# A change to a kernel

A Trainium2 kernel in raw Bass. Each change is traced through the code before it is run; then its result is given, and at the end why.

## The inputs

From the reference program:

~~~python
kernel_name = 'mk_decoder_postln_d1_seqx_r4_9bbc1a'
~~~

The reference program's inputs, by name, type and shape:

~~~text
x: float32 [8, 256, 512]
ctx_512: float32 [8, 256, 128]
L0_attn_Wq: float32 [512, 512]
L0_attn_Wk: float32 [512, 128]
L0_attn_Wv: float32 [512, 128]
L0_attn_Wo: float32 [512, 512]
L0_xattn_Wq: float32 [512, 512]
L0_xattn_Wkv_expand: float32 [1024, 128]
L0_xattn_Wout: float32 [512, 512]
L0_ffn_amp_w: float32 [512, 512]
L0_ffn_amp_b: float32 [512]
L0_ffn_ph_w: float32 [512, 512]
L0_ffn_ph_b: float32 [512]
L0_ffn_ent_w: float32 [2, 512, 2048]
L0_ffn_ent_b: float32 [2, 2048]
L0_ffn_ent_pw: float32 [2, 2048, 512]
L0_ffn_ent_pb: float32 [2, 512]
L0_ffn_path_w: float32 [2, 2, 512, 512]
L0_ffn_path_b: float32 [2, 2, 512]
L0_ffn_phase: float32 [2, 2, 512]
L0_ffn_ln3_g: float32 [2, 512]
L0_ffn_ln3_b: float32 [2, 512]
L0_ffn_ln4_g: float32 [2, 512]
L0_ffn_ln4_b: float32 [2, 512]
~~~

## The kernel

This version passes the check below. Parts that the changes do not touch are left out, as marked.

~~~python
from contextlib import ExitStack
import concourse.bass as bass
from concourse import mybir
F32 = mybir.dt.float32
F32R = mybir.dt.float32r
BF16 = mybir.dt.bfloat16
ALU = mybir.AluOpType
ACT = mybir.ActivationFunctionType
AX = mybir.AxisListType
P = 128
B, S, D = 8, 256, 512
L = 128
NH, HD = 16, 32
NKV = 4
KT = D // P
TT = S // P
# ... lines 17 to 21 left out
BT = 4
# ... lines 23 to 30 left out
KV = NKV * HD
OFF_K = 0
OFF_V = OFF_K + KT * KV
OFF_Q = OFF_V + KT * KV
OFF_WO = OFF_Q + KT * D
W_ATT = OFF_WO + KT * D
OFF_CKV, OFF_CQ, OFF_COUT = 0, OFF_Q, OFF_WO
# ... lines 38 to 41 left out
class Plan:
    def __init__(self, full, drained, s_hi=None):
        self.full, self.drained = full + [s_hi], drained + [None]
        self.base = [1] * len(self.full)
        self.count = [0] * len(self.full)
        self.per = [0] * len(self.full)
        self.at = {}
        self.ring = 0
    def after(self, it=0):
        p = Plan(self.full[:-1], self.drained[:-1], self.full[-1])
# ... lines 52 to 55 left out
        self.per = list(self.count)
# ... lines 57 to 59 left out
        self.at[name] = (bank, self.count[bank])
    def take_hi(self, name):
        self.take(("hi", name), len(self.full) - 1)
    def bank(self, name):
        return self.at[name][0]
    def value(self, it, name):
        bank, k = self.at[name]
        return it * self.per[bank] + (self.base[bank] + k)
    def begin(self, eng):
        for sem in self.full + self.drained:
            if sem is not None:
                eng.sem_inc(sem, 1)
class Banks:
    def __init__(self, eng, plan, it):
        self.eng, self.plan, self.it = eng, plan, it
    def wait_free(self, name):
        self.eng.wait_ge(self.plan.drained[self.plan.bank(name)], self.plan.value(self.it, name) - 1)
    def wait_full(self, name):
        self.eng.wait_ge(self.plan.full[self.plan.bank(name)], self.plan.value(self.it, name))
    def wait_hi(self, name):
        self.wait_full(("hi", name))
    def wait_drained(self, name):
        self.eng.wait_ge(self.plan.drained[self.plan.bank(name)], self.plan.value(self.it, name))
    def filled(self, name, ins):
        ins.then_inc(self.plan.full[self.plan.bank(name)], 1)
    def drain(self, name, ins):
        ins.then_inc(self.plan.drained[self.plan.bank(name)], 1)
def wait_alone(eng, sem, value, s_passed):
    eng.wait_ge(sem, value)
    eng.sem_inc(s_passed, 1)
def split_products(t, out, lhs, rhs, kts, first=True, last=True):
# ... lines 91 to 95 left out
def build(nc, A):
    with ExitStack() as whole:
        def sem(name):
            return whole.enter_context(nc.semaphore(name))
        def sb(ctx, name, shape, dt=F32):
            return ctx.enter_context(nc.sbuf_tensor(name, shape, dt))
        banks = [whole.enter_context(nc.psum_tensor(f"bank{i}", [P, 512], F32)) for i in range(8)]
# ... lines 103 to 107 left out
        s_const, s_passed = sem("s_const"), sem("s_passed")
        with ExitStack() as ctx:
            attention_phase(nc, ctx, sb, sem, A, banks, zone, zone_raw, xb0, ident, s_const, s_passed)
        with ExitStack() as ctx:
            ffn_phase(nc, ctx, sb, sem, A, banks, zone, xb0, ident, s_passed)
class Turn:
    def __init__(self, before, own, after, base, r=None, stride=0):
        self.before, self.own, self.after = before, own, after
        self.base, self.r, self.stride = base, r, stride
        self.par = base % 2
        self.unit, self.units = 0, 0
    def lin(self, per, off=0):
        const = per * self.base + off
        return const if self.r is None else self.r * (per * self.stride) + const
    def groups(self, first, per=1, off=0):
        return self.lin(per * NG, per * (first + 1) + off)
    def steps(self):
        return NG if self.own else 2
    def copied_by_scalar(self):
        return (0,) if self.own == "self" else (0, 1)
    def scored(self, i):
        return self.own is not None
    def turned(self, i):
        return i > 0 if self.before is None else (self.own is not None or i == 0)
    def closed(self, i):
        return i > 1 if self.before is None else (self.own is not None or i < 2)
    def group_kind(self, i):
        return self.own if i >= 0 else self.before
    def fillers(self, i):
        own, after = self.own, self.after
# ... lines 138 to 154 stand in the diff
            out[0] += [U, U, ("cq", 2), U]
            if wo == "wo":
                out[1] += [U, ("cq", 3), U, ("wo", 0), ("cv", 0), ("cv", 1), ("x1t", 0), U, ("x1t", 1)]
                out[2] += [U, ("wo", 1), ("ck", 0), U, ("cq", 0)]
                out[3] += [U, U, ("cq", 1), ("ck", 1)]
            else:
                out[1] += [U, ("cq", 3), U, ("cv", 0), ("cv", 1), ("x1t", 0), ("x1t", 1)]
                out[2] += [U, ("wout", 0), ("ck", 0), U, ("cq", 0)]
                out[3] += [U, ("wout", 1), U, ("cq", 1), ("ck", 1)]
        elif own == "cross":
# ... lines 165 to 171 left out
        n = self.unit
        for j, slot in enumerate(out):
            told = []
            for name in slot:
                if name != U:
                    told.append(name)
                    continue
                told.append(("fu", n))
                row = {1: n // 4 * 2 + 3, 3: n // 4 * 2 + 4}.get(n % 4, NL * ET)
                if row < NL * ET:
                    told.append(("sp", row))
                n += 1
# ... lines 184 to 241 stand in the diff
    RR = 3
    raw = sb(ctx, "raw", [P, RR, 2, D])
    GR = 2 * RR
    gate_raw = raw[:, :, :, :].rearrange("p k z d -> p (k z) d")
    xT_raw = raw[:, 1, :, :].rearrange("p z (k s) -> p (z k) s", s=S)
    bias_sum = sb(ctx, "bias_sum", [P, D])
# ... lines 248 to 250 left out
    xT = sb(ctx, "xT", [P, 2, 2, KT, S], F32R)
    ctx_raw = sb(ctx, "ctx_raw", [P, S])
    ctxT = sb(ctx, "ctxT", [P, 2, S], F32R)
    stage = sb(ctx, "stage", [P, HG, 2, S], F32R)
    kstage = sb(ctx, "kstage", [P, 2, 2 * S], F32R)
    K3 = 3 * HD
    q3 = sb(ctx, "q3", [P, NG, HG, S], F32R)
    k3 = sb(ctx, "k3", [P, NG // 2, HG, 2, S], F32R)
    sv = sb(ctx, "sv", [P, 2, TT, KV])
    bias_sums = [bias_sum[:, :], sv[:, :, :, :].rearrange("p b t k -> p (b t k)")]
    cv = sb(ctx, "cv", [P, TT, D])
    PW = S // 2 + S
    UNITS = "ABC"
# ... lines 264 to 269 left out
    rT = sb(ctx, "rT", [P, 2, S])
# ... lines 271 to 278 left out
    mask = sb(ctx, "mask", [P, S])
# ... lines 280 to 288 left out
    s_xT, s_ctx, s_x, s_x1 = sem("s_xT"), sem("s_ctx"), sem("s_x"), sem("s_x1")
    s_xo = sem("s_xo")
    s_x0, s_xh, s_xs = sem("s_x0"), sem("s_xh"), sem("s_xs")
    s_ch, s_cs = sem("s_ch"), sem("s_cs")
    s_qst = [sem(f"s_qst{i}") for i in range(HG)]
    s_kst = sem("s_kst")
    s_S, s_max, s_exp, s_T = sem("s_S"), sem("s_max"), sem("s_exp"), sem("s_T")
    s_cp = [sem(f"s_cp{u}") for u in "ABC"]
    s_rden, s_wide = sem("s_rden"), sem("s_wide_r")
    s_O, s_rT, s_o = sem("s_O"), sem("s_rT"), sem("s_o")
# ... lines 299 to 305 stand in the diff
        pr.count(pro.at, pro.hi_at, name)
    first = Turn(None, "self", "self", 0)
    selfs = [Turn("self", "self", "self", 1), Turn("self", "self", "self", 2)]
    last_self = Turn("self", "self", "cross", B - 1)
    first_cross = Turn("self", "cross", "cross", B)
    crosses = [Turn("cross", "cross", "cross", n) for n in range(B + 1, 2 * B - 1)]
    last_cross = Turn("cross", "cross", None, 2 * B - 1)
    flush = Turn("cross", None, None, 2 * B)
    ROUNDS = (B - 2) // 2
    unit_at, unit_turn = 0, {}
    for ts in ([first], selfs, [last_self], [first_cross], *([t] for t in crosses), [last_cross], [flush]):
        for t in ts:
            if len(ts) == 2:
                t.r, t.rounds, t.stride = 0, ROUNDS, 2
            t.unit = unit_at
            t.fillers(0)
            unit_at += t.units
            for i in range(t.steps()):
                unit_turn.update({name[1]: t for name in t.fillers(i) if name[0] == "fu"})
        pr.turn(ts)
    assert unit_at == 2 * ET * NL
    def every_turn(eng, body):
# ... lines 328 to 338 left out
    U = len(UNITS)
# ... lines 340 to 370 left out
    with nc.Block() as block:
        @block.sync
        def _(q):
            xT_of = A["xT"].rearrange("(k p) (b s) -> b p k s", p=P, b=B)
            ctx_of = A["ctxT"].rearrange("p (b s) -> b p s", b=B)
            x_of, x1_of, x2_of = (A[n].rearrange("b (t p) d -> b p t d", p=P) for n in ("x", "x1", "x2"))
            def load_weights(n):
                k = w_raw[n].shape[1] // A[n].shape[1]
                q.dma_start(w_raw[n].rearrange("p (k n) -> p k n", k=k), A[n].rearrange("(k p) n -> p k n", p=P)).then_inc(s_wraw[n], 16)
# ... lines 380 to 386 left out
            def load_row(row):
# ... lines 388 to 391 left out
                for z, n in enumerate(("ent_wT", "ent_pw")):
                    q.dma_start(raw[:, row % RR, z, :], A[n][l, kt * P:(kt + 1) * P, :]).then_inc(s_fraw[row % RR], 16)
            def load_gate(g):
# ... lines 395 to 400 left out
                q.dma_start(gate_raw[:, g % GR, :], A["gate_w"][w, c * P:(c + 1) * P, :]).then_inc(s_graw[g % GR], 16)
            def sum_out(t, n):
# ... lines 403 to 405 left out
                q.dma_start(A["fd"][l, 0][:, m, :], acc[:, m, :]).then_inc(s_fd[m], 16)
                if m == KT - 1:
                    wait_alone(q, s_fb, ET * (l + 1), s_passed)
                    q.dma_start(A["fd"][l, 0][:, KT, :], bias_sums[l]).then_inc(s_fd[KT], 16)
            def path_index(t):
                return t.par, (t.base // 2 if t.r is None else t.r + t.base // 2)
            def load_path(t):
                wait_alone(q, s_pst, t.lin(16), s_passed)
                l, k = path_index(t)
                q.dma_start(pair, A["path_w"][l][k]).then_inc(s_pw, 16)
            def store_path(t):
                wait_alone(q, s_pc, t.lin(1, 1), s_passed)
                l, k = path_index(t)
                q.dma_start(A["fd"][l, 1].rearrange("p k d -> k p d")[k], pair[:, 0, :]).then_inc(s_pst, 16)
            q.dma_start(xT_raw, xT_of[0]).then_inc(s_xT, 16)
            q.dma_start(wave16, A["phase"]).then_inc(s_phase, 16)
# ... lines 422 to 424 left out
            def store(t):
                wait_alone(q, s_norm, t.lin(TT), s_passed)
                to = x1_of[t.lin(1, -1)] if t.before == "self" else x2_of[t.lin(1, -1 - B)]
                q.dma_start(to, xres[:, :, :]).then_inc(s_xo, 16)
                wait_alone(q, s_xo, t.lin(16), s_passed)
            def stack_q(t, name, n):
# ... lines 431 to 433 left out
                if n.base > 0:
                    wait_alone(q, s_S, n.lin(U * NG, U * (i + 1 - NG)), s_passed)
                for row, part in enumerate((0, 1, 0)):
                    q.dma_start(q3[row:K3:3, i, :, :].bitcast(F32), stage[:, i, part, :].bitcast(F32)).then_inc(s_qst[i], 16)
            def stack_k(t, name, n):
# ... lines 439 to 441 left out
                if kind == "sk" and n.base > 1:
                    wait_alone(q, s_S, n.lin(U * NG, -U * NG), s_passed)
                if kind == "ck":
                    wait_alone(q, s_S, n.lin(U * NG, U * (2 * i + 2 - NG)), s_passed)
                for row, part in enumerate((0, 0, 1)):
                    rows = slice(row, K3, 3)
                    if kind == "sk":
                        q.dma_start(k3[rows, n.par, :, 1, :].bitcast(F32), kstage[:, part, 0:S].bitcast(F32)).then_inc(s_kst, 16)
# ... lines 450 to 453 left out
            def stack(t, name):
# ... lines 455 to 457 left out
                elif name[0] in ("sq", "cq"):
# ... lines 459 to 461 left out
            def body(t):
                if t is first:
                    wait_alone(q, s_xs, 1, s_passed)
                    q.dma_start(xT_raw, xT_of[1]).then_inc(s_xT, 16)
                if t is last_self:
# ... lines 467 to 470 left out
                if t in (first_cross, crosses[0]):
                    if t is first_cross:
                        pr.wait_full(q, last_self, ("x1t", TT - 1))
                        q.sem_inc(s_passed, 1)
                    else:
                        wait_alone(q, s_wlo, C_OUTPUTS, s_passed)
                    q.dma_start(x1b[:, :, :], x1_of[t.lin(1, 1 - B)]).then_inc(s_x1, 16)
                if t.own == "cross" and t.after == "cross":
# ... lines 479 to 487 stand in the diff
                    if i == 0 and t is first:
                        load_weights("w_o")
                        q.dma_start(ctx_raw[:, :], ctx_of[0]).then_inc(s_ctx, 16)
                        q.dma_start(eb[:, :].rearrange("p (l k) -> p l k", l=NL), A["ent_b"].rearrange("l p k -> p l k")).then_inc(s_eb, 16)
                        wait_alone(q, s_mod, MOD_LINKS, s_passed)
                        q.dma_start(A["mod"].rearrange("(n p) -> n p", p=P), wave16).then_inc(s_modst, 16)
                    if i == 1 and t is first:
                        wait_alone(q, s_modst, 16, s_passed)
                        q.dma_start(modb, A["mod"].partition_broadcast(P).rearrange("p (n d) -> p n d", d=D)).then_inc(s_modb, 16)
                        q.dma_start(pair, A["path_w"][0][0]).then_inc(s_pw, 16)
                    if i == 2 and t is first:
                        load_piece(0)
                        load_piece(1)
                        q.dma_start(acc[:, :, :], A["path_b"].rearrange("l w d -> (l w d)").partition_broadcast(P).rearrange("p (n d) -> p n d", d=D)).then_inc(s_pb, 16)
                    if i == 1 and t.own == "self" and t.after == "self" and t is not first:
                        load_path(t)
                    if t is last_self and i == 0:
# ... lines 505 to 508 left out
                    if t is last_self and i == 1:
                        for l in range(NL):
                            wait_alone(q, s_pbm, 2 * l + 2, s_passed)
                            q.dma_start(A["fd"][l, 1][:, KT, :], acc[:, NP * l, :]).then_inc(s_pbst, 16)
                        wait_alone(q, s_xs, B, s_passed)
                        for row in range(RR - 1):
                            load_row(row)
                    if t is first_cross and i in (1, 2):
                        if i == 1:
                            pr.wait_full(q, t, ("x1t", TT - 1))
# ... lines 519 to 521 left out
                    if t in crosses[:-1] and i == 2:
                        pr.wait_full(q, t, ("x1t", TT - 1))
                        q.sem_inc(s_passed, 1)
                        q.dma_start(x1b[:, :, :], x1_of[t.lin(1, 2 - B)]).then_inc(s_x1, 16)
# ... lines 526 to 528 left out
                    if t is last_cross and i == 1:
                        for m in range(KT):
                            wait_alone(q, s_fd[m], 16 * NL, s_passed)
                        q.dma_start(acc[:, :, :], A["x2"].rearrange("(n b) (t p) d -> n p (b t) d", p=P, b=BT // TT)[0]).then_inc(s_xb0, 16)
                for i in range(t.steps()):
                    for name in t.fillers(i):
                        if name[0] == "sp":
                            if name[1] == 0:
                                store_path(t)
                                wait_alone(q, s_pst, 16 * B, s_passed)
# ... lines 539 to 555 left out
        def _(g):
# ... lines 557 to 564 left out
            def split(hi, lo, raw, s_h, s_l, n, parts=1):
# ... lines 566 to 573 left out
            HALF = D // 2
            halves = (slice(0, HALF), slice(HALF, D))
            def body(t):
# ... lines 577 to 581 left out
                def split_output(i):
                    n = t.groups(i)
                    wait_alone(g, s_o, n, s_passed)
                    par = t.par if i >= 0 else 1 - t.par
                    split(oT[:, par, 0, i % NG, :], oT[:, par, 1, i % NG, :], o32[:, i % 2, :], s_oh, s_os, n)
                def split_x():
                    wait_alone(g, s_xT, t.lin(16, 32), s_passed)
                    split(xT[:, 1 - t.par, 0, :, :], xT[:, 1 - t.par, 1, :, :], xT_raw, s_xh, s_xs, t.lin(1, 1), parts=KT)
                def split_ctx():
# ... lines 591 to 593 left out
                    wait_alone(g, s_ctx, t.lin(16, 32 - 16 * B), s_passed)
# ... lines 595 to 608 left out
                def gate_lo(n):
                    g.wait_ge(s_ghi, n + 1)
                    for k in range(2):
                        at, of = slice(n * D + k * HALF, n * D + (k + 1) * HALF), halves[k]
                        ins = g.tensor_tensor(gates[:, 1, at], gate_raw[:, n % GR, of], gates[:, 0, at].bitcast(F32), ALU.subtract)
                    ins.then_inc(s_glo, 1)
                def path():
                    n = t.lin(1)
                    wait_alone(g, s_pw, t.lin(16, 16), s_passed)
                    if t is first:
                        g.wait_ge(s_modb, 16)
                    for w in range(NP):
                        for c in halves:
                            ins = g.tensor_tensor(pair[:, w, c], pair[:, w, c], modb[:, NP * t.par + w, c], ALU.mult)
                    ins.then_inc(s_pm, 1)
                    wait_alone(g, s_pm, t.lin(1, 1), s_passed)
# ... lines 625 to 637 left out
                for i in range(t.steps()):
                    if t.turned(i):
                        copies(i - 1)
                    if t.closed(i):
                        split_output(i - 2)
                    if t.own == "self" and i == (2 if t is last_self else 3):
# ... lines 644 to 650 stand in the diff
                            rstd_of(name)
                        elif name[0] == "sp":
                            row_lo(name[1])
                        elif name[0] == "gs":
                            gate_lo(name[1])
                    if i == 1 and t.after == "cross":
# ... lines 657 to 659 left out
        def _(s):
            def weights(first, last):
                for n in range(first, last):
# ... lines 663 to 665 left out
                    else:
                        m = n - OUTPUTS
                        off, (src, s_home, value) = CROSS_PIECES[m][2], piece_home(m)
                        s.wait_ge(s_home, value)
                    s.activation(W[:, 0, off:off + D], src, ACT.Copy).then_inc(s_whi, 1)
            def hi(t, name, out, scale=1.0):
                pr.wait_full(s, t, name)
                src = pr.tile(t, name, banks)[:, 0:512 if len(out.shape) == 3 else out.shape[1]]
                if len(out.shape) == 3:
                    src = src.rearrange("p (k s) -> p k s", k=KT)
                s.activation(out, src, ACT.Copy, scale=scale).then_inc(pr.s_hi, 1)
            def values(t, name, out):
                pr.wait_full(s, t, name)
                pr.drain(t, name, s.activation(out, pr.tile(t, name, banks)[:, 0:out.shape[1]], ACT.Copy))
            def projection(t, name):
                kind, i = name
                if kind in ("sq", "cq"):
                    uses = t.lin(LOADS, LOADS if i < 2 else 0)
# ... lines 684 to 686 left out
                elif kind == "sk":
                    if t.base >= 0:
                        s.wait_ge(s_kst, t.lin(LOADS, LOADS))
                    hi(t, name, kstage[:, 0, 0:S])
                elif kind == "ck":
                    s.wait_ge(s_kst, t.lin(2 * LOADS, LOADS * (B + i) - 2 * LOADS * (B - 1)))
# ... lines 693 to 700 stand in the diff
                    row_hi(i)
                elif kind == "gs":
                    if i == 0:
                        pr.wait_full(s, unit_turn[unit_at - 1], ("fu", unit_at - 1))
                    s.wait_ge(s_graw[i % GR], 16 * (i // GR + 1))
                    s.activation(gates[:, 0, i * D:(i + 1) * D], gate_raw[:, i % GR, :], ACT.Copy).then_inc(s_ghi, 1)
            def row_hi(row):
                if row == 0:
                    s.wait_ge(s_wlo, OUTPUTS)
                if row == 2:
                    s.wait_ge(s_wlo, OUTPUTS + PARKED)
                    s.wait_ge(s_pc, B)
# ... lines 713 to 716 left out
                s.activation(tiles[:, row % 4, 0, :, :], raw[:, row % RR, :, :], ACT.Copy).then_inc(s_fhi, 1)
            s.wait_ge(s_mod, MOD_LINKS - 1)
            s.activation(wave16, wave16, ACT.Sin).then_inc(s_sin, 1)
            s.wait_ge(s_xT, 16)
            s.activation(xT[:, 0, 0, :, :], xT_raw, ACT.Copy).then_inc(s_x0, 1)
            weights(0, QUERIES)
# ... lines 723 to 729 stand in the diff
                            s.wait_ge(s_T, t.groups(i - 2, U, u + 1))
                        s.wait_ge(s_max, t.groups(i - 1, U, u + 1))
                        heads = range(HG) if u == 0 else range(2 * (u - 1), 2 * u)
                        width, qt = (P, 0) if u == 0 else (S, 1)
                        for c, j in enumerate(heads):
                            ins = s.activation(prob[:, u, c * width:(c + 1) * width], banks[u][:, c * width:(c + 1) * width], ACT.Exp,
                                               scale=-1.0, bias=nmax[:, i % 2, qt, j:j + 1], accum_out=den[:, i % 2, qt, j:j + 1])
                        ins.then_inc(s_exp, 1)
                    def copy(u):
                        s.wait_ge(s_T, t.groups(i - 2, U, u + 1))
                        bank = banks[T_BANKS[(U * (i - 1) + u) % 2]]
                        if u == 0:
                            if t.closed(i):
                                s.wait_ge(s_O, t.groups(i - 2))
                            out, src = probT[:, :, 0:P], bank[:, :].rearrange("p (j q) -> p j q", j=HG)
                        else:
                            out, src = probT[:, 2 * (u - 1):2 * u, P:PW], bank[:, :].rearrange("p (j q) -> p j q", j=2)
                        s.activation(out, src, ACT.Copy).then_inc(s_cp[u], 1)
                    for u in range(U):
                        if u in t.copied_by_scalar() and t.turned(i):
# ... lines 750 to 761 stand in the diff
                    for name in t.fillers(i):
                        projection(t, name)
                    if t is first_cross and i == 2:
                        pr.wait_full(s, t, ("wo", TT - 1))
                    weights(*split_at(t, i, False))
            every_turn(s, body)
        @block.vector
        def _(v):
            def weights(first, last):
                for n in range(first, last):
# ... lines 772 to 777 left out
            def lo(t, name, hi, out, scale=1.0):
                pr.wait_hi(v, t, name)
                src = pr.tile(t, name, banks)[:, 0:512 if len(out.shape) == 3 else out.shape[1]]
                if len(out.shape) == 3:
                    src = src.rearrange("p (k s) -> p k s", k=KT)
                pr.drain(t, name, v.scalar_tensor_tensor(out, src, scale, hi.bitcast(F32), ALU.mult, ALU.subtract))
            def projection(t, name):
                kind, i = name
                if kind in ("sq", "cq"):
                    lo(t, name, stage[:, i, 0, :], stage[:, i, 1, :], SCALE)
                elif kind == "sk":
                    lo(t, name, kstage[:, 0, 0:S], kstage[:, 1, 0:S])
                elif kind == "ck":
                    lo(t, name, kstage[:, 0, :], kstage[:, 1, :])
# ... lines 792 to 797 stand in the diff
                    add_unit(t, name)
            def row_bias(row):
                l, kt = divmod(row, ET)
                if row == 0:
                    v.wait_ge(s_eb, 16)
# ... lines 803 to 810 left out
            def add_unit(t, name):
# ... lines 812 to 823 left out
                pr.drain(t, name, ins)
# ... lines 825 to 842 left out
            v.tensor_tensor(xT[:, 0, 1, :, :], xT_raw, xT[:, 0, 0, :, :].bitcast(F32), ALU.subtract).then_inc(s_xs, 1)
# ... lines 844 to 847 left out
            def body(t):
                def maxima(i, u):
                    wait_alone(v, s_S, t.groups(i - 1, U, u + 1), s_passed)
                    width, qt = (P, 0) if u == 0 else (S, 1)
                    for c, j in enumerate(range(HG) if u == 0 else range(2 * (u - 1), 2 * u)):
                        scored = banks[u][:, c * width:(c + 1) * width]
                        ins = v.tensor_tensor_reduce(scored, scored, mask[:, S - width:S], scale=-1.0, scalar=3e38, op0=ALU.add, op1=ALU.min,
                                                     accum_out=nmax[:, i % 2, qt, j:j + 1])
                    ins.then_inc(s_max, 1)
                def probT_tile(i, u):
                    v.wait_ge(s_T, t.groups(i - 1, U, u + 1))
                    bank = banks[T_BANKS[(U * i + u) % 2]]
                    v.tensor_copy(probT[:, 2 * (u - 1):2 * u, P:PW], bank[:, :].rearrange("p (j q) -> p j q", j=2)).then_inc(s_cp[u], 1)
                def reciprocals(i):
                    v.wait_ge(s_exp, t.groups(i, U))
# ... lines 863 to 869 stand in the diff
                    v.tensor_tensor(o32[:, i % 2, :], bank[:, 0:S], rT[:, i % 2, :], ALU.mult).then_inc(s_o, 1)
                def step(i):
                    for u in range(U):
                        if t.scored(i):
# ... lines 874 to 880 stand in the diff
                def add_and_measure(name):
                    kind, i = name
                    n = t.lin(TT, i + 1 - TT)
                    pr.wait_full(v, t, name)
                    v.wait_ge(s_x, t.lin(16))
                    ins = v.tensor_tensor(xres[:, i, :], pr.tile(t, name, banks)[:, :], xres[:, i, :], ALU.add)
                    pr.drain(t, name, ins)
# ... lines 888 to 896 left out
                for i in range(t.steps()):
# ... lines 898 to 902 left out
                    for name in t.fillers(i):
                        if name[0] in ("wo", "wout"):
# ... lines 905 to 907 left out
                        elif name[0] != "gs":
                            projection(t, name)
                    if ready and i == t.steps() - 1:
                        normalise(*ready)
                    weights(*split_at(t, i, False))
            every_turn(v, body)
# ... lines 914 to 931 stand in the diff
                                                  lambda h, c: weight(off, h, c, 0, D), range(KT)))
            def fused(t, name):
                n = name[1]
# ... lines 935 to 941 stand in the diff
                                     lambda h, k: tiles[:, (row + k) % 4, h, 1, :], range(2), last=not starts)
                if starts:
                    ins = t_.matmul(bank[:, cols], ident[:, :], ident[:, :], start=False, stop=True, skip_group_check=True)
                pr.filled(t, name, ins)
            def projection(t, name):
                kind, i = name
                tok, own, nxt = slice(i * P, (i + 1) * P), t.par, 1 - t.par
                if kind == "sk":
                    t_.wait_ge(s_xs, t.lin(1, 2))
                    feature_major(t, name, lambda h, c: W[:, h, OFF_K + c * KV:OFF_K + (c + 1) * KV], lambda h, c: xT[:, nxt, h, c, :], range(KT))
                elif kind == "sv":
                    token_major(t, name, lambda h, c: xT[:, own, h, c, tok], lambda h, c: W[:, h, OFF_V + c * KV:OFF_V + (c + 1) * KV], range(KT), KV)
                elif kind in ("sq", "cq"):
                    par, off = nxt if i < 2 else own, OFF_Q if kind == "sq" else OFF_CQ
                    if kind == "cq" and i == 0:
                        for u in range(TT):
                            pr.wait_drained(t_, t, ("x1t", u))
                    feature_major(t, name, lambda h, c: weight(off, h, c, i * P, P), lambda h, c: xT[:, par, h, c, :], range(KT))
# ... lines 960 to 966 stand in the diff
                    pr.filled(t, name, ins)
                elif kind == "cv":
                    token_major(t, name, lambda h, c: ctxT[:, h, tok], lambda h, c: weight(OFF_CKV, h, 1, 0, D), [0], D)
                elif kind == "fu":
                    fused(t, name)
                elif kind == "wo":
                    project_out(t, name, OFF_WO)
                elif kind == "wout":
                    project_out(t, name, OFF_COUT)
# ... lines 976 to 982 stand in the diff
            t_.wait_ge(s_xs, 1)
            for name in PROLOGUE:
                t_.wait_ge(s_wlo, KEYS if name[0] == "sk" else QUERIES)
                projection(pro, name)
            t_.wait_ge(s_wlo, VALUES)
            t_.wait_ge(s_const, 5)
            def body(t):
                def stacked(i):
                    t_.wait_ge(s_qst[i], t.lin(LOADS, LOADS))
                    if t.own == "self":
                        g = 2 * t.par + 1
                        if i == 0:
                            t_.wait_ge(s_kst, t.lin(LOADS, LOADS))
                    else:
                        g = i
                        if i % 2 == 0:
                            t_.wait_ge(s_kst, t.lin(2 * LOADS, LOADS * (B + i // 2 + 1) - 2 * LOADS * B))
                    return k3[0:K3, g // 2, :, g % 2, :], q3[0:K3, i, :, :]
                def scores(i, u, kh, qh):
                    bank = banks[u]
                    if t.turned(i):
                        t_.wait_ge(s_exp, t.groups(i - 2, U, u + 1))
                    width, at = (P, 0) if u == 0 else (S, P)
                    heads = list(range(HG) if u == 0 else range(2 * (u - 1), 2 * u))
                    for c, j in enumerate(heads):
                        ins = t_.matmul(bank[:, c * width:(c + 1) * width], qh[:, j, at:at + P], kh[:, j, 0:width], start=c == 0, stop=c == len(heads) - 1, skip_group_check=True)
                    ins.then_inc(s_S, 1)
                def transposes(i, u):
                    t_.wait_ge(s_exp, t.groups(i - 1, U, u + 1))
                    if u == 2:
# ... lines 1013 to 1018 stand in the diff
                    ins.then_inc(s_T, 1)
                def outputs(i):
                    n = t.groups(i)
                    bank = banks[O_BANK]
                    g = i % NG
                    own = t.group_kind(i)
                    par = t.par if i >= 0 else 1 - t.par
                    for u in range(U):
                        t_.wait_ge(s_cp[u], n)
                    if t.before or i > 0:
                        t_.wait_ge(s_o, t.groups(i - 1))
                    if i == 0:
                        for u in range(TT):
                            pr.wait_drained(t_, t, ("sv" if own == "self" else "cv", u))
                    for kt in range(2):
                        for j in range(HG):
                            v_ = cv[:, kt, HD * (HG * g + j):HD * (HG * g + j + 1)] if own == "cross" else sv[:, par, kt, HD * j:HD * (j + 1)]
                            t_.matmul(bank[HD * j:HD * (j + 1), kt * P:S], v_, probT[:, j, kt * S:S + kt * P],
# ... lines 1037 to 1040 left out
                    ins.then_inc(s_O, 1)
                for i in range(t.steps()):
# ... lines 1043 to 1051 left out
                    for name in t.fillers(i):
# ... lines 1053 to 1056 left out
                        if name in (("wo", 0), ("wout", 0)):
                            t_.wait_ge(s_wlo, OUTPUTS if name[0] == "wo" else C_OUTPUTS)
# ... lines 1059 to 1076 left out
def ffn_phase(nc, ctx, sb, sem, A, banks, zone, xb0, ident, s_passed):
# ... lines 1078 to 1084 left out
    xT = sb(ctx, "x2T", [P, 2, KT, BT * P], F32R)
# ... lines 1086 to 1122 left out
    full = [sem(f"s3_full{i}") for i in range(8)]
    drained = [sem(f"s3_drained{i}") for i in range(8)]
# ... lines 1125 to 1127 left out
    plan_pro = Plan(full, drained)
# ... lines 1129 to 1147 left out
    with nc.Block() as block:
        @block.sync
        def _(q):
            x2_of = A["x2"].rearrange("(n b) (t p) d -> n p (b t) d", p=P, b=BT // TT)
            q.dma_start(cols[:, :], A["cols"]).then_inc(s_cols, 16)
            def load_stage(n):
                q.dma_start(stage_raw[n], A["fd"][n // 2, n % 2][:, 0:KT, :]).then_inc(s_wraw[n], 16)
            load_stage(0)
            load_stage(1)
            for l in range(NL):
                q.dma_start(sums[:, l, :], A["fd"][l, 0][:, KT, :]).then_inc(s_sums, 16)
                q.dma_start(bias[:, 2 * l + 1, :], A["fd"][l, 1][:, KT, :]).then_inc(s_pbias, 16)
            q.dma_start(ent_bias, A["ent_pb"].rearrange("l d -> (l d)").partition_broadcast(P).rearrange("p (l d) -> p l d", l=NL)).then_inc(s_sums, 16)
            load_stage(2)
            load_stage(3)
            q.dma_start(lng[:, :], A["ln_g"].partition_broadcast(P)).then_inc(s_ln, 16)
            q.dma_start(lnb[:, :], A["ln_b"].partition_broadcast(P)).then_inc(s_ln, 16)
# ... lines 1165 to 1178 left out
        def _(g):
# ... lines 1180 to 1186 left out
            for l in range(NL):
                g.wait_ge(s_wraw[2 * l + 1], 16)
                for c in range(KT):
                    own = stage_raw[2 * l + 1][:, c, c * P:(c + 1) * P]
                    g.tensor_tensor(own, own, ident[:, :], ALU.add).then_inc(s_id, 1)
# ... lines 1192 to 1229 left out
        def _(s):
            s.preload_act_table_set("silu_and_others")
            s.wait_ge(s_c, 4)
            def stage_hi(n):
# ... lines 1234 to 1236 left out
                for c in range(KT):
                    at = (n * KT + c) * D
                    s.activation(W[:, 0, at:at + D], stage_raw[n][:, c, :], ACT.Copy).then_inc(s_whi, 1)
            def x2T_hi(k, i):
                k.wait_full(("xt", i))
                bank = banks[k.plan.bank(("xt", i))][:, :].rearrange("p (k s) -> p k s", k=KT)
                s.activation(xT[:, 0, :, i * P:(i + 1) * P], bank, ACT.Copy).then_inc(s_hi, 1)
            def gates(k, block):
# ... lines 1245 to 1247 left out
                for m in range(KT):
# ... lines 1249 to 1252 left out
                    k.drain(("ph", m), s.activation(wave[:, m % 2, :], banks[k.plan.bank(("ph", m))][:, :], ACT.Tanh, bias=cols[:, KT + m:KT + m + 1]))
# ... lines 1254 to 1258 left out
                    k.drain(("amp", m), s.activation(amp[:, m % 2, :], banks[k.plan.bank(("amp", m))][:, :], ACT.Tanh, bias=half_ampb[:, m:m + 1], scale=0.5))
                    s.wait_ge(s_h0, n)
                    s.activation(hT[:, 0, m, :], wave[:, m % 2, :], ACT.Copy, scale=SQRT_HALF).then_inc(s_h0hi, 1)
# ... lines 1262 to 1270 left out
            def body(b, plan, last):
                k = Banks(s, plan, 0)
                def hT_of(u):
# ... lines 1274 to 1280 left out
                    k.drain(("tr", u), ins)
                    k.wait_drained(("tr", u))
                    i = u % BT
                    s.activation(hT[:, 0, :, i * P:(i + 1) * P], ht[:, u % HT, :, :], ACT.Copy).then_inc(s_hhi, 1)
# ... lines 1285 to 1293 left out
        def _(v):
            def x2T_lo(k, i, n):
                v.wait_ge(s_hi, n)
                bank = banks[k.plan.bank(("xt", i))][:, :].rearrange("p (k s) -> p k s", k=KT)
                k.drain(("xt", i), v.tensor_tensor(xT[:, 1, :, i * P:(i + 1) * P], bank, xT[:, 0, :, i * P:(i + 1) * P].bitcast(F32), ALU.subtract))
# ... lines 1299 to 1305 left out
            def stage_lo(n):
                for c in range(KT):
                    at = (n * KT + c) * D
                    v.wait_ge(s_whi, n * KT + c + 1)
                    v.tensor_tensor(W[:, 1, at:at + D], stage_raw[n][:, c, :], W[:, 0, at:at + D].bitcast(F32), ALU.subtract).then_inc(s_wlo, 1)
# ... lines 1311 to 1315 left out
            for m in range(KT):
# ... lines 1317 to 1319 left out
                if m == 1:
                    v.wait_ge(s_sums, 16 * (NL + 1))
                    for l in range(NL):
                        k.wait_full(("eb", l))
                        k.drain(("eb", l), v.tensor_tensor(bias[:, 2 * l, :], banks[plan_pro.bank(("eb", l))][:, :], ent_bias[:, l, :], ALU.add))
# ... lines 1325 to 1330 left out
            def body(b, plan, last):
# ... lines 1332 to 1341 left out
                def unit(u):
# ... lines 1343 to 1346 left out
                    k.drain(("mm", u), v.tensor_tensor(y[:, i, :], banks[plan.bank(("mm", u))][:, :], bias[:, s_, :], ALU.add))
# ... lines 1348 to 1447 left out
def layout(inputs):
# ... lines 1449 to 1455 left out
    wo = a["attn_Wo"].reshape(NKV, NH // NKV, HD, D).transpose(1, 0, 2, 3).reshape(D, D)
# ... lines 1457 to 1481 left out
def kernel(**inputs):
# ... lines 1483 to 1486 left out
    A = {n: nc.dram_tensor(f"in_{n}", v.shape, mybir.dt.from_np(v.dtype), kind="ExternalInput").ap() for n, v in arrays.items()}
    A["out"] = nc.dram_tensor("out", (B, S, D), F32, kind="ExternalOutput").ap()
    for n, shape in (("x1", (B, S, D)), ("x2", (B, S, D)), ("fd", (NL, 2, P, KT + 1, D)), ("mod", (NL * NP * D,))):
        A[n] = nc.dram_tensor(n, shape, F32, kind="Internal").ap()
# ... lines 1491 to 1493 left out
~~~

## The check

Each version is built for the chip and then run in the instruction-level simulator with its race detector on. The run must end, and the outputs must be finite and agree with the reference within bounds. A version can fail by a data race, a semaphore race, a deadlock, NaN or inf, wrong values, a read of memory that it has not written, or a refusal by the build. The simulator fills memory that was never written with NaN and refuses most reads of bytes that still belong to an earlier tile.

## Change 1, to the kernel above

~~~diff
--- before.py
+++ after.py
@@ -138,17 +138,17 @@
         wo = {"self": "wo", "cross": "wout", None: None}[self.before]
         U, out = ("fu", None), [[], [], [], []]
         if own == "self":
-            out[0] += [("sv", 0), ("sq", 2), ("sv", 1)]
+            out[0] += [("sv", 0), ("sv", 1), ("sq", 2)]
             out[1] += [("sq", 3)]
-            if wo:
-                out[1] += [(wo, 0)]
             if after == "self":
-                out[2] += [("sk", 0), ("sq", 0)]
+                out[1 if wo else 2] += [("sk", 0)]
                 if wo:
+                    out[2] += [(wo, 0)]
                     out[3] += [(wo, 1)]
+                out[2] += [("sq", 0)]
                 out[3] += [("sq", 1)]
             else:
-                out[1] += [("x1t", 0), ("x1t", 1)]
+                out[1] += [("x1t", 0), ("x1t", 1), ("wo", 0)]
                 out[2] += [("ck", 0), ("cq", 0), ("sp", 0), ("sp", 1)]
                 out[3] += [("wo", 1), ("cq", 1), ("ck", 1), ("sp", 2)]
         elif own == "cross" and after:
@@ -184,58 +184,78 @@
             out[j] = told
         self.units = n - self.unit
         return out[i]
+    def borrowed(self, i, j, n):
+        if n < 3 or not self.own:
+            return None
+        unit = {2 if self.own == "self" and i == 0 else 1: 1, 3 if n > 3 else -1: 2}.get(j)
+        return None if unit is None else T_BANKS[(UNITS_OF_STEP * (i - 1) + unit) % 2]
+    def tile_unit(self, name):
+        return next(u for u in (1, 2) if R_BANKS[self.at[name][0]] == T_BANKS[(UNITS_OF_STEP * (self.slot[name] - 1) + u) % 2])
     def products(self):
         return [item for i in range(self.steps()) for item in self.fillers(i) if item[0] not in NO_PRODUCT]
 NO_PRODUCT = ("sp", "gs")
+UNITS_OF_STEP = 3
 PROLOGUE = [("sk", 0), ("sq", 0), ("sq", 1)]
 SPLIT = ("sk", "sq", "ck", "cq", "x1t")
 STACKED = ("sk", "sq", "ck", "cq")
 P_BANKS = (3, 4)
 T_BANKS, O_BANK = (5, 6), 7
+R_BANKS = P_BANKS + T_BANKS
 class Products:
     def __init__(self, full, drained, s_hi):
         self.full, self.drained, self.s_hi = full, drained, s_hi
-        self.made, self.split = 0, 0
+        self.made, self.split, self.turns_taken = [0, 0, 0, 0], 0, 0
     def turn(self, turns):
         rounds = 1 if turns[0].r is None else turns[0].rounds
-        made, split = self.made, self.split
+        made, split, taken = list(self.made), self.split, self.turns_taken
         for t in turns:
-            t.at, t.hi_at = {}, {}
-            for name in t.products():
-                self.count(t.at, t.hi_at, name)
-        per, per_hi = self.made - made, self.split - split
-        assert rounds == 1 or per % 2 == 0
+            t.at, t.hi_at, t.slot, t.past = {}, {}, {}, []
+            for i in range(t.steps()):
+                t.past.append(list(self.made))
+                names = [name for name in t.fillers(i) if name[0] not in NO_PRODUCT]
+                for j, name in enumerate(names):
+                    t.slot[name] = i
+                    self.count(t.at, t.hi_at, name, t.borrowed(i, j, len(names)))
+        per, per_hi = [a - b for a, b in zip(self.made, made)], self.split - split
+        assert rounds == 1 or (self.turns_taken - taken) % 2 == 0
         for t in turns:
             t.per, t.per_hi = per, per_hi
-        self.made, self.split = made + rounds * per, split + rounds * per_hi
-    def count(self, at, hi_at, name):
-        at[name] = self.made
-        self.made += 1
+        self.made, self.split = [a + rounds * b for a, b in zip(made, per)], split + rounds * per_hi
+    def count(self, at, hi_at, name, bank=None):
+        if bank is None:
+            bank = P_BANKS[self.turns_taken % 2]
+            self.turns_taken += 1
+        n = R_BANKS.index(bank)
+        self.made[n] += 1
+        at[name] = n, self.made[n]
         if name[0] in SPLIT:
             self.split += 1
             hi_at[name] = self.split
-    def bank(self, t, name):
-        return t.at[name] % 2
     def value(self, t, name):
-        n = t.at[name] // 2 + 1
-        return n if t.r is None else t.r * (t.per // 2) + n
+        bank, n = t.at[name]
+        return n if t.r is None else t.r * t.per[bank] + n
     def tile(self, t, name, banks):
-        return banks[P_BANKS[self.bank(t, name)]]
+        return banks[R_BANKS[t.at[name][0]]]
     def wait_free(self, eng, t, name):
-        if t.at[name] >= 2:
-            n = t.at[name] // 2
-            eng.wait_ge(self.drained[self.bank(t, name)], n if t.r is None else t.r * (t.per // 2) + n)
+        bank, n = t.at[name]
+        if n > 1:
+            eng.wait_ge(self.drained[bank], n - 1 if t.r is None else t.r * t.per[bank] + n - 1)
+    def wait_past(self, eng, t, i, bank):
+        n = R_BANKS.index(bank)
+        past = t.past[i][n]
+        if past > 0:
+            eng.wait_ge(self.drained[n], past if t.r is None else t.r * t.per[n] + past)
     def wait_full(self, eng, t, name):
-        eng.wait_ge(self.full[self.bank(t, name)], self.value(t, name))
+        eng.wait_ge(self.full[t.at[name][0]], self.value(t, name))
     def wait_hi(self, eng, t, name):
         n = t.hi_at[name]
         eng.wait_ge(self.s_hi, n if t.r is None else t.r * t.per_hi + n)
     def wait_drained(self, eng, t, name):
-        eng.wait_ge(self.drained[self.bank(t, name)], self.value(t, name))
+        eng.wait_ge(self.drained[t.at[name][0]], self.value(t, name))
     def filled(self, t, name, ins):
-        ins.then_inc(self.full[self.bank(t, name)], 1)
+        ins.then_inc(self.full[t.at[name][0]], 1)
     def drain(self, t, name, ins):
-        ins.then_inc(self.drained[self.bank(t, name)], 1)
+        ins.then_inc(self.drained[t.at[name][0]], 1)
 LOADS = 3 * 16
 def attention_phase(nc, ctx, sb, sem, A, banks, zone, zone_raw, acc, ident, s_const, s_passed):
     W = sb(ctx, "w_att", [P, 2, W_ATT], F32R)
@@ -299,7 +319,7 @@
     s_oh, s_os = sem("s_oh"), sem("s_os")
     s_bn, s_agg = sem("s_bn"), sem("s_agg")
     s_var, s_rstd, s_norm = sem("s_var"), sem("s_rstd"), sem("s_norm")
-    pr = Products([sem("s1_full0"), sem("s1_full1")], [sem("s1_drained0"), sem("s1_drained1")], sem("s1_hi"))
+    pr = Products([sem(f"s1_full{i}") for i in range(4)], [sem(f"s1_drained{i}") for i in range(4)], sem("s1_hi"))
     pro = Turn(None, None, "self", -1)
     pro.at, pro.hi_at = {}, {}
     for name in PROLOGUE:
@@ -479,9 +499,6 @@
                     wait_alone(q, s_cs, t.lin(1, 1 - B), s_passed)
                     q.dma_start(ctx_raw[:, :], ctx_of[t.lin(1, 1 - B)]).then_inc(s_ctx, 16)
                 def between(i):
-                    if i == 0 and t.after == "self" and t is not first:
-                        wait_alone(q, s_xs, t.lin(1, 1), s_passed)
-                        q.dma_start(xT_raw, xT_of[t.lin(1, 1)]).then_inc(s_xT, 16)
                     if i == 0 and t.before:
                         src = x_of[t.lin(1, -1)] if t.before == "self" else x1_of[t.lin(1, -1 - B)]
                         q.dma_start(xres[:, :, :], src).then_inc(s_x, 16)
@@ -644,7 +661,7 @@
                         path()
                     if t is last_self and i < NL:
                         path_bias(i)
-                    if i == 1 and t.after == "self":
+                    if i == (1 if t is first else 0) and t.after == "self":
                         split_x()
                     for name in t.fillers(i):
                         if name[0] in ("wo", "wout"):
@@ -693,8 +710,6 @@
                     hi(t, name, kstage[:, 0, :])
                 elif kind == "x1t":
                     hi(t, name, xT[:, 1 - t.par, 0, :, i * P:(i + 1) * P])
-                elif kind == "sv":
-                    values(t, name, sv[:, t.par, i, :])
                 elif kind == "cv":
                     values(t, name, cv[:, i, :])
                 elif kind == "sp":
@@ -723,7 +738,11 @@
             for name in PROLOGUE:
                 projection(pro, name)
             weights(QUERIES, VALUES)
+            xT_of = A["xT"].rearrange("(k p) (b s) -> b p k s", p=P, b=B)
             def body(t):
+                if t.after == "self" and t is not first:
+                    wait_alone(s, s_xs, t.lin(1, 1), s_passed)
+                    s.dma_start(xT_raw, xT_of[t.lin(1, 1)]).then_inc(s_xT, 16)
                 def step(i):
                     def exponentials(u):
                         if t.turned(i):
@@ -750,12 +769,6 @@
                             copy(u)
                         if t.scored(i):
                             exponentials(u)
-                        if u == 0 and t.closed(i):
-                            n = t.groups(i - 2)
-                            s.wait_ge(s_O, n)
-                            if t.before or i > 2:
-                                s.wait_ge(s_o, t.groups(i - 3))
-                            s.activation(rT[:, i % 2, :], banks[O_BANK][:, S:2 * S], ACT.Copy).then_inc(s_rT, 1)
                 for i in range(t.steps()):
                     step(i)
                     weights(*split_at(t, i, True))
@@ -792,6 +805,9 @@
                 elif kind == "x1t":
                     x1T = xT[:, 1 - t.par, :, :, i * P:(i + 1) * P]
                     lo(t, name, x1T[:, 0, :, :], x1T[:, 1, :, :])
+                elif kind == "sv":
+                    pr.wait_full(v, t, name)
+                    pr.drain(t, name, v.tensor_copy(sv[:, t.par, i, :], pr.tile(t, name, banks)[:, 0:KV]))
                 elif kind == "sp":
                     row_bias(i)
                 elif kind == "fu":
@@ -863,7 +879,9 @@
                     v.reciprocal(rden[:, i % 2, :, :], den[:, i % 2, :, :]).then_inc(s_rden, 1)
                 def output(i):
                     n = t.groups(i)
+                    v.wait_ge(s_O, n)
                     bank = banks[O_BANK]
+                    v.tensor_copy(rT[:, i % 2, :], bank[:, S:2 * S]).then_inc(s_rT, 1)
                     v.wait_ge(s_rT, n)
                     if t.before or i >= 2:
                         v.wait_ge(s_os, t.groups(i - 2))
@@ -874,7 +892,7 @@
                             maxima(i, u)
                         if u == 0 and t.turned(i):
                             reciprocals(i - 1)
-                        if u == 1 and t.closed(i):
+                        if u == 0 and t.closed(i):
                             output(i - 2)
                         if u not in t.copied_by_scalar() and t.turned(i):
                             probT_tile(i - 1, u)
@@ -914,18 +932,24 @@
             v.wait_ge(s_norm, B * 2 * TT)
         @block.tensor
         def _(t_):
+            def free(t, name):
+                pr.wait_free(t_, t, name)
+                if t.at[name][0] >= len(P_BANKS):
+                    i = t.slot[name]
+                    if t.before or i > 0:
+                        t_.wait_ge(s_cp[t.tile_unit(name)], t.groups(i - 1))
             def feature_major(t, name, w, src, kts, at=0):
-                pr.wait_free(t_, t, name)
+                free(t, name)
                 pr.filled(t, name, split_products(t_, pr.tile(t, name, banks)[:, 0:S], w, src, kts))
             def token_major(t, name, src, w, kts, width):
-                pr.wait_free(t_, t, name)
+                free(t, name)
                 pr.filled(t, name, split_products(t_, pr.tile(t, name, banks)[:, 0:width], src, w, kts))
             def weight(off, h, row, first_, n):
                 return W[:, h, off + row * D + first_:off + row * D + first_ + n]
             def project_out(t, name, off):
                 kind, i = name
                 par = 1 - t.par
-                pr.wait_free(t_, t, name)
+                free(t, name)
                 if i == 0:
                     t_.wait_ge(s_os, t.lin(NG))
                 pr.filled(t, name, split_products(t_, pr.tile(t, name, banks)[:, :], lambda h, c: oT[:, par, h, c, i * P:(i + 1) * P],
@@ -935,7 +959,7 @@
                 chunk, m = n // KT, n % KT
                 row, cols = 2 * chunk, slice(m * P, (m + 1) * P)
                 starts = chunk % (ET // 2) == 0
-                pr.wait_free(t_, t, name)
+                free(t, name)
                 t_.wait_ge(s_flo, row + 2)
                 bank = pr.tile(t, name, banks)
                 ins = split_products(t_, bank[:, :], lambda h, k: tiles[:, (row + k) % 4, h, 0, cols],
@@ -960,7 +984,7 @@
                 elif kind == "ck":
                     if i == 0:
                         t_.wait_ge(s_cs, t.lin(1, 2 - B))
-                    pr.wait_free(t_, t, name)
+                    free(t, name)
                     for g in (0, 1):
                         ins = split_products(t_, pr.tile(t, name, banks)[:, g * S:(g + 1) * S], lambda h, c: weight(OFF_CKV, h, 0, (2 * i + g) * P, P),
                                              lambda h, c: ctxT[:, h, :], [0], first=g == 0)
@@ -976,7 +1000,7 @@
                 elif kind == "x1t":
                     if i == 0:
                         t_.wait_ge(s_x1, t.lin(16, 32 - 16 * B))
-                    pr.wait_free(t_, t, name)
+                    free(t, name)
                     for c in range(KT):
                         ins = t_.transpose(pr.tile(t, name, banks)[:, c * P:(c + 1) * P], x1b[:, i, c * P:(c + 1) * P], ident[:, :])
                     pr.filled(t, name, ins)
@@ -1013,6 +1037,7 @@
                         t_.wait_ge(s_cp[0], t.groups(i))
                     elif t.before or i > 0:
                         t_.wait_ge(s_cp[u + 1], t.groups(i - 1))
+                        pr.wait_past(t_, t, i + 1, T_BANKS[(U * i + u) % 2])
                     bank = banks[T_BANKS[(U * i + u) % 2]]
                     for c in range(HG):
                         ins = t_.transpose(bank[:, c * P:(c + 1) * P], prob[:, u, c * P:(c + 1) * P], ident[:, :])
~~~

### Trace

1. The diff, hunk by hunk.
   - `fillers`: in self turns `sv` 1 comes before `sq` 2, and `sk`, `wo` and `x1t` change places.
   - New `borrowed`, `tile_unit`, `UNITS_OF_STEP`, `R_BANKS`: some products leave banks 3/4 for banks 5/6.
   - `Products`: counts become one per bank over four banks, with `t.past`, `t.slot` and `wait_past` added.
   - Semaphores `s1_full` and `s1_drained` grow to four each.
   - The `xT_raw` load moves from the sync queue to the scalar queue at turn start; `split_x` moves to step 0 except in `first`.
   - `sv` evacuation and the `rT` copy move from ScalarE to VectorE, and `output(i - 2)` moves to u = 0.
   - TensorE products call `free`, which adds a `s_cp` wait for a borrowed bank.
   - `transposes` gains `wait_past` inside its `elif`.

2. New filler order. For `first`, `before` is None, so `wo` is None. Step 0 is `[sv0, sv1, sq2]`, step 1 `[sq3]`, step 2 `[sk0, sq0]`, step 3 `[sq1]`. A middle self turn has step 0 `[sv0, sv1, sq2]`, step 1 `[sq3, sk0]`, step 2 `[wo0, sq0]`, step 3 `[wo1, sq1]`. `last_self` step 1 is `[sq3, x1t0, x1t1, wo0]`. The earlier `sk` needs `s_xs >= t.lin(1, 2)`, which `split_x` at step 0 supplies.

3. Which products borrow? `borrowed` needs n ≥ 3 and an own kind. For a self step 0 the key is j = 2, unit 1; n = 3, so the other key is -1. `sq2` of every self turn therefore borrows at i = 0. Its bank is `T_BANKS[(3 * (0 - 1) + 1) % 2]` = `T_BANKS[-2 % 2]` = `T_BANKS[0]` = bank 5. In `last_self` step 1, j = 1 borrows unit 1, `T_BANKS[1]` = 6, and j = 3 borrows unit 2, bank 5.

4. Bank counting. The prologue uses `sk0` in bank 3, `sq0` in bank 4, `sq1` in bank 3. In `first`, `sv0` takes bank 4, `sv1` bank 3, `sq2` bank 5 with count 1, and `sq3` bank 4. For `sq2`, `wait_free` has n = 1 and skips. In `free`, `t.before` is None and i = 0, so no `s_cp` wait either; no transpose has used bank 5 yet, so filling it is harmless. In the rounds, each bank adds `t.r * t.per[bank]`, and the alternating pair is guarded by the parity assert. These counts agree between writer and waiter.

5. A middle turn: can a transpose overwrite a borrowed bank? After `sq2` at step 0, step 1 runs the transposes of group 0. For u = 0, `T_BANKS[(3 * 0 + 0) % 2]` is bank 5. `t.before` is set, so `wait_past(t_, t, 1, 5)` uses `past[1]`, which includes `sq2`. TensorE waits for the drain, and u = 2 follows in queue order. This closes for turns that have a `before`. At i = -1, `past[0]` covers every earlier turn.

6. The same place in `first`. `transposes(0, 0)` executes `t_.wait_ge(s_exp, t.groups(i - 1, U, u + 1))`, which is `s_exp >= 1`. Then u is not 2, and the `elif t.before or i > 0` is `None or False`. The added `wait_past` sits inside that branch and is skipped. The transposes write all 512 columns of bank 5, while `sq2` has its result in columns 0 to 255 of bank 5.

7. Is the drain of `sq2` ordered before this write by another route? Its readers are ScalarE `hi(...)` with `s_hi` and VectorE `lo(...)` with the drained increment. ScalarE runs `step(0)` first, giving `s_exp` 1, 2, 3, and only afterwards the fillers `sv`, `sq2`. So `s_exp >= 1` precedes the `hi` read and cannot cover it. VectorE likewise runs its three `maxima(0, u)` before `lo` of `sq2`.

8. Do the scores of group 1 give an order? `scores(1, 0)` waits on `s_exp` at `t.groups(-1, U, 1)` = 1, again group 0, unit 0. `stacked(1)` waits `s_qst[1] >= 48`, filled from the prologue's `sq1`, not `sq2`. `s_qst[2]`, which does imply `sq2` was evacuated, is waited only for group 2. `sq3` uses bank 4 and does not wait on bank 5. TensorE program order places `sq2`'s matmuls before the transposes but says nothing about the two readers. The step loop head, lines 1043 to 1051, is left out; every printed wait in the helpers leaves the pair unordered.

9. What does overlap mean? The Trainium skill's PSUM page says a TensorE write and a ScalarE or VectorE read in the same bank and quadrant must be ordered by a semaphore; the chip does not arbitrate. Here all quadrants coincide, and bytes 0 to 1023 of bank 5 are the same bytes. A late `lo` could even subtract from transposed probabilities.

10. The moved load. `s_xs >= t.lin(1, 1)` precedes the scalar DMA; for turn 1 this is 2, set by the split in `first`. It then raises `s_xT`, and `split_x` waits `t.lin(16, 32)` = 48, the third load. `split_x` at step 0 overwrites `xT[:, 1 - t.par]`, last read by the previous turn's `sv`, `sq2`, `sq3`. GpSimd passes `split_output(-2)` first, whose `s_o` follows TensorE outputs issued after those products; matmuls complete in order. That closes.

11. The evacuation moves. `tensor_copy` from PSUM to fp32 SBUF is legal on VectorE. `output(i)` now waits `s_O` before its copy and waits its own `s_rT` before the multiply, so the same-engine read is covered. The `rT` slot is reused two groups later, behind the `s_rT` wait of the group between, whose copy VectorE issues after the multiply that read the slot. `sv` readers wait on the drained count in `outputs`, which VectorE now raises. No wait cycle appears among these.

12. Weighing. The counts, the moved DMA and the moved copies hold. The fault met first is in `first`: TensorE's transposes of group 0, unit 0 into bank 5 against the ScalarE and VectorE reads of `sq2` there, since `wait_past` is behind a condition that is false. The missing order exists on every schedule, so the race detector is expected to report a data race before any value is compared. The remaining doubt lies in the unprinted loop head.

Verdict before the run: it fails with a data race (chance of passing: 10 in 100).

### Result

The version failed with a data race.

~~~text
PsumBankConflict: PSUM bank conflict (core 0): Activation READ(bank5) and the earlier PE WRITE(bank5) both use PSUM bank 5, partitions 0-31, and nothing orders them: the earlier instruction is PE instruction #88 and engine Activation is only synchronized with PE instructions through #80.
Prior Instruction I-5482 :  PE Matmult out=[dt.float32@bank5_set+384:[[512, 128], [1, 128]]] in=[dt.float32@ident_set:[[128, 128], [1, 128]], dt.float32@prob_set+384:[[1536, 128], [1, 128]]] start_tensor_calc=True stop_tensor_calc=True is_transpose=True tile_size=(128, 128) tile_position=(0, 0)  update:S[s_T]++1
Current Instruction I-1982 : ACT Activation wait:S[s1_full2]>=1 out=[dt.float32r@stage_set+1024:[[2048, 128], [1, 256]]] in=[dt.float32@bank5_set:[[512, 128], [1, 256]], 0, 0.1767766952966369, 0] func=ActivationFunctionType.Copy  update:S[s1_hi]++1
~~~

## Trying a fix

Step 6 found it. PE instruction #88, writing `bank5+384` from `prob+384`, is the last unit-0 transpose. Activation's read into `stage+1024`, waiting for `s1_full2` at 1, is `hi` for `sq2`. In `first`, `elif t.before or i > 0` skips the needed `wait_past`.

~~~diff
--- before.py
+++ after.py
@@ -1038,5 +1038,5 @@
                     elif t.before or i > 0:
                         t_.wait_ge(s_cp[u + 1], t.groups(i - 1))
-                        pr.wait_past(t_, t, i + 1, T_BANKS[(U * i + u) % 2])
+                    pr.wait_past(t_, t, i + 1, T_BANKS[(U * i + u) % 2])
                     bank = banks[T_BANKS[(U * i + u) % 2]]
                     for c in range(HG):
~~~

In `first`, TensorE now waits for one drain of bank 5. VectorE's `lo` gives it after `s_hi`, so both readers are covered. Unit 1 sees a past count of 0; unit 2 repeats unit 0's count. Scores of group 0 and the product precede the wait, so no cycle shows in printed lines. The main risk is another fault in moved fillers or copies, hidden by this one and resting on left-out loop lines. Chance of passing: 77 in 100.

The patched version passed the check.

The pass confirms that the unconditional `wait_past` orders group 0's transposes in `first` after `sq` 2 is drained; the patched version was not run on a chip. The patch cures the fault. At u = 2 it repeats a wait already met at u = 0, so it adds no order there. It gives up no borrowed bank and no moved load or copy.

## Why change 1 failed

The deciding rule is in the message and in the Trainium skill's PSUM page: two engines on the same bank and quadrant need an ordering. Before the change, products used banks 3 and 4 alone, so the first transposes into bank 5 had no earlier product there to wait for. By that page a chip could be harmed, with a collision error and wrong reads if the two accesses overlap in time, or with an overwritten `sq` 2 if the write comes first; not run.

The trace in hindsight. The forecast was right. Steps 6 and 7 decided it. One detail in step 7 is false: it places "the fillers `sv`, `sq2`" after the exponentials on ScalarE, but the change moves the `sv` evacuation to VectorE, so of these two ScalarE evacuates `sq` 2 alone. The finding does not depend on it. Steps 8 and 12 left a doubt about the unprinted head of the TensorE step loop; the message settles it, since that read and that write are reported unordered. The VectorE half of the pair is likely, as the message names only Activation. The pass of the patched version supports the closures in steps 5, 10 and 11 within the simulator.

To carry over. When a PSUM bank gets a second kind of user, check that the wait guarding it holds in the very first turn too, especially if it was placed inside a condition written for the old user's reuse of the bank.
